# A change to a kernel

A Trainium2 kernel in Tile. Each change is traced through the code before it is run; then its result is given, and at the end why.

## The inputs

From the reference program:

~~~python
kernel_name = 'mk_flamingo_gated_d1_seqx_r8_ee8ec2'
~~~

The reference program's inputs, by name, type and shape:

~~~text
x: float32 [32, 128, 128]
ctx_1024: float32 [32, 128, 128]
g_xattn: float32 [1]
g_ffn: float32 [1]
L0_xattn_Wqkv: float32 [128, 384]
L0_xattn_bqkv: float32 [384]
L0_xattn_Wqkv_aux: float32 [128, 384]
L0_xattn_bqkv_aux: float32 [384]
L0_xattn_Wo: float32 [128, 128]
L0_xattn_bo: float32 [128]
L0_xattn_g: float32 [16]
L0_ffn_gate_w: float32 [64, 128]
L0_ffn_gate_bias: float32 [64]
L0_ffn_We_gate: float32 [64, 128, 64]
L0_ffn_We_up: float32 [64, 128, 64]
L0_ffn_We_down: float32 [64, 64, 128]
L0_ffn_Ws_gate: float32 [128, 64]
L0_ffn_Ws_up: float32 [128, 64]
L0_ffn_Ws_down: float32 [64, 128]
~~~

## The kernel

This version passes the check below.

~~~python
import math
from contextlib import ExitStack
import concourse.bass as bass
import concourse.tile as tile
from concourse import mybir
from concourse.bass import IndirectOffsetOnAxis, ds, ts
from concourse.masks import make_identity
from concourse._compat import with_exitstack
F32 = mybir.dt.float32
I32 = mybir.dt.int32
U32 = mybir.dt.uint32
AF = mybir.ActivationFunctionType
ALU = mybir.AluOpType
AX = mybir.AxisListType
PSUM = bass.MemoryType.PSUM
P = 128
H = 16
DH = 8
SLOT = 32
MX = 2 * DH
BG = 4
E = 64
F = 64
NPAIR = E // 2
PQ = 2
ROUNDS = (3, 3)
QT = 4
NG, TG, TOPK = 8, 4, 8
ROUTE_SCALE = 2.5
BIG = 3.0e38
EPS = 1e-5
ROUND = 12582912.0
AFTER = mybir.DependencyInfo(mybir.DependencyClass.Sync, mybir.DependencyReason.DATA)
@with_exitstack
def gated_block_kernel(
    ctx: ExitStack,
    tc: tile.TileContext,
    x: bass.AP,
    ctx_1024: bass.AP,
    g_xattn: bass.AP,
    g_ffn: bass.AP,
    Wqkv: bass.AP,
    bqkv: bass.AP,
    Wqkv_aux: bass.AP,
    bqkv_aux: bass.AP,
    Wo: bass.AP,
    bo: bass.AP,
    g_head: bass.AP,
    gate_w: bass.AP,
    gate_bias: bass.AP,
    We_gate: bass.AP,
    We_up: bass.AP,
    We_down: bass.AP,
    Ws_gate: bass.AP,
    Ws_up: bass.AP,
    Ws_down: bass.AP,
    out: bass.AP,
):
    nc = tc.nc
    B, S, D = x.shape
    NBLK = B // BG
    TB = BG * S
    const = ctx.enter_context(tc.tile_pool(name="const", bufs=1))
    keep = ctx.enter_context(tc.tile_pool(name="keep", bufs=1))
    dram = ctx.enter_context(tc.tile_pool(name="dram", bufs=1, space=bass.MemoryType.DRAM))
    ictx = ExitStack()
    init = ictx.enter_context(tc.tile_pool(name="init", bufs=1))
    x_sb = []
    for bg in range(NBLK):
        t = keep.tile([P, BG, D], F32, tag=f"x{bg}", name=f"x{bg}")
        x_sb.append(t)
        nc.sync.dma_start(out=t, in_=x[bg * BG : (bg + 1) * BG].rearrange("b t d -> t b d"))
    wqkv_sb = const.tile([P, 3 * D], F32, name="wqkv_sb")
    nc.scalar.dma_start(out=wqkv_sb, in_=Wqkv)
    wqkva_sb = const.tile([P, 3 * D], F32, name="wqkva_sb")
    nc.scalar.dma_start(out=wqkva_sb, in_=Wqkv_aux)
    wo_sb = const.tile([P, D], F32, name="wo_sb")
    for r in range(2):
        for g in range(4):
            p0, h0 = r * 64 + g * MX, g * SLOT + r * MX
            nc.scalar.dma_start(out=wo_sb[p0 : p0 + MX, :], in_=Wo[h0 : h0 + MX, :])
    gw_sb = init.tile([E, D], F32, name="gw_sb")
    nc.scalar.dma_start(out=gw_sb, in_=gate_w)
    brow = init.tile([1, 2, 3 * D], F32, name="brow")
    nc.scalar.dma_start(out=brow[:, 0, :], in_=bqkv.unsqueeze(0))
    nc.scalar.dma_start(out=brow[:, 1, :], in_=bqkv_aux.unsqueeze(0))
    def load_rows(src, n, name, pool=const):
        t = pool.tile([P, n], F32, name=name)
        nc.scalar.dma_start(out=t, in_=src.partition_broadcast(P))
        return t
    gx = load_rows(g_xattn, 1, "gx", init)
    gf = load_rows(g_ffn, 1, "gf", init)
    gh = load_rows(g_head, H, "gh", init)
    bv_bc = load_rows(bqkv[2 * D : 3 * D], D, "bv_bc", init)
    bva_bc = load_rows(bqkv_aux[2 * D : 3 * D], D, "bva_bc", init)
    bo_bc = load_rows(bo, D, "bo_bc", init)
    gb_bc = load_rows(gate_bias, E, "gb_bc")
    wgu_sb = keep.tile([P, 2, E, F], F32, name="wgu_sb")
    wsgu_sb = keep.tile([P, 2, F], F32, name="wsgu_sb")
    wsd_sb = keep.tile([F, D], F32, name="wsd_sb")
    def load_expert_weights(step):
        e0, e1 = step * E // NBLK, (step + 1) * E // NBLK
        for n, w in enumerate((We_gate, We_up)):
            nc.sync.dma_start(
                out=wgu_sb[:, n, e0:e1, :], in_=w[e0:e1].rearrange("e d f -> d e f")
            )
        if step == 0:
            nc.sync.dma_start(out=wsgu_sb[:, 0, :], in_=Ws_gate)
            nc.sync.dma_start(out=wsgu_sb[:, 1, :], in_=Ws_up)
            nc.sync.dma_start(out=wsd_sb, in_=Ws_down)
    NT = [-(-(n * TB * TOPK // P + E - 1) // QT) * QT for n in ROUNDS]
    xslot = [dram.tile([n * P, D], F32, tag=f"xs{c}", name=f"xslot{c}") for c, n in enumerate(NT)]
    yslot = [dram.tile([n * P, D], F32, tag=f"ys{c}", name=f"yslot{c}") for c, n in enumerate(NT)]
    NSP = sum(ROUNDS)
    zero = keep.tile([P, 8 * D], F32, name="zero")
    nc.gpsimd.memset(zero, 0.0)
    def clear_slots():
        for c, n in enumerate(NT):
            rows = xslot[c].rearrange("(a p r) d -> a p (r d)", p=P, r=8)
            for a in range(n // 8):
                nc.sync.dma_start(out=rows[a], in_=zero)
                yield
    ident = const.tile([P, P], F32, name="ident")
    make_identity(nc, ident)
    one = init.tile([1, 1], F32, name="one")
    nc.gpsimd.memset(one, 1.0)
    eps_t = const.tile([P, 1], F32, name="eps_t")
    nc.gpsimd.memset(eps_t, EPS)
    mhalf = const.tile([P, BG], F32, name="mhalf")
    nc.gpsimd.memset(mhalf, -0.5)
    lower = const.tile([P, NG, NG], F32, name="lower")
    nc.gpsimd.memset(lower, 1.0)
    nc.gpsimd.affine_select(
        out=lower,
        in_=lower,
        compare_op=ALU.is_gt,
        fill=0.0,
        base=0,
        pattern=[[1, NG], [-1, NG]],
        channel_multiplier=0,
    )
    ones = const.tile([P, P], F32, name="ones")
    nc.gpsimd.memset(ones, 1.0)
    before = const.tile([P, P], F32, name="before")
    nc.gpsimd.affine_select(
        out=before,
        in_=ones,
        compare_op=ALU.is_gt,
        fill=0.0,
        base=0,
        pattern=[[1, P]],
        channel_multiplier=-1,
    )
    number = const.tile([P, E], F32, name="number")
    nc.gpsimd.iota(
        number, [[1, E]], base=0, channel_multiplier=0, allow_small_or_imprecise_dtypes=True
    )
    tcol = const.tile([P, 2], F32, name="tcol")
    nc.gpsimd.iota(
        tcol, [[P, 2]], base=0, channel_multiplier=1, allow_small_or_imprecise_dtypes=True
    )
    tgx = const.tile([P, 1], F32, name="tgx")
    nc.scalar.activation(tgx, gx, AF.Tanh)
    tgf = const.tile([P, 1], F32, name="tgf")
    nc.scalar.activation(tgf, gf, AF.Tanh)
    gcoef = init.tile([P, 2, H], F32, name="gcoef")
    nc.scalar.activation(gcoef[:, 1, :], gh, AF.Sigmoid)
    nc.vector.tensor_scalar(gcoef[:, 0, :], gcoef[:, 1, :], -1.0, 1.0, ALU.mult, ALU.add)
    wv_sb = const.tile([P, 2, D], F32, name="wv_sb")
    for kind, w in enumerate((wqkv_sb, wqkva_sb)):
        nc.vector.tensor_tensor(
            wv_sb[:, kind].rearrange("p (h e) -> p h e", e=DH),
            w[:, 2 * D : 3 * D].rearrange("p (h e) -> p h e", e=DH),
            gcoef[:, kind, :].unsqueeze(2).to_broadcast([P, H, DH]),
            ALU.mult,
        )
    nc.vector.tensor_scalar(wo_sb, wo_sb, tgx, None, ALU.mult)
    cv = init.tile([P, 2, 2, 4, MX], F32, name="cv")
    for kind, bias in enumerate((bv_bc, bva_bc)):
        for r in range(2):
            nc.vector.tensor_tensor(
                cv[:, kind, r].rearrange("p g (j e) -> p g j e", e=DH),
                bias.rearrange("p (g r j e) -> p r g j e", r=2, j=2, e=DH)[:, r],
                gcoef[:, kind, :]
                .rearrange("p (g r j) -> p r g j", r=2, j=2)[:, r]
                .unsqueeze(3)
                .to_broadcast([P, 4, 2, DH]),
                ALU.mult,
            )
    cvs = init.tile([P, D], F32, name="cvs")
    nc.vector.tensor_tensor(
        cvs,
        cv[:, 0].rearrange("p r g e -> p (r g e)"),
        cv[:, 1].rearrange("p r g e -> p (r g e)"),
        ALU.add,
    )
    wpad = const.tile([P, 3, 2, 4, SLOT], F32, name="wpad")
    nc.gpsimd.memset(wpad, 0.0)
    bpad = init.tile([1, 3, 2, 4, SLOT], F32, name="bpad")
    nc.gpsimd.memset(bpad, 0.0)
    nc.gpsimd.memset(bpad[:, 1:3, :, :, MX : MX + 1], 1.0)
    for n, (w, br, off) in enumerate(((wqkv_sb, 0, 0), (wqkv_sb, 0, D), (wqkva_sb, 1, D))):
        nc.vector.tensor_copy(
            wpad[:, n, :, :, 0:MX],
            w[:, off : off + D].rearrange("p (g r e) -> p r g e", r=2, e=MX),
        )
        nc.vector.tensor_copy(
            bpad[:, n, :, :, 0:MX],
            brow[:, br, off : off + D].rearrange("p (g r e) -> p r g e", r=2, e=MX),
        )
    blk = init.tile([P, H, DH], F32, name="blk")
    nc.gpsimd.memset(blk, 1.0)
    for base, step, mult in ((0, -DH, 1), (DH - 1, DH, -1)):
        nc.gpsimd.affine_select(
            out=blk,
            in_=blk,
            compare_op=ALU.is_ge,
            fill=0.0,
            base=base,
            pattern=[[step, H], [0, DH]],
            channel_multiplier=mult,
        )
    mask = const.tile([P, 4], F32, name="mask")
    nc.vector.tensor_reduce(
        mask, blk[:, :, 0].rearrange("p (g j) -> p j g", j=4), AX.X, ALU.add
    )
    bcol = const.tile([P, 3, 2], F32, name="bcol")
    gwT = const.tile([P, E], F32, name="gwT")
    tgbo = const.tile([P, D], F32, name="tgbo")
    with tc.tile_pool(name="ps_init", bufs=1, space=PSUM) as psi:
        bps = psi.tile([P, 6], F32, name="bps")
        for n in range(3):
            for r in range(2):
                nc.tensor.matmul(
                    bps[:, n * 2 + r : n * 2 + r + 1],
                    bpad[:, n, r].rearrange("p g e -> p (g e)"),
                    one,
                    start=True,
                    stop=True,
                )
        nc.vector.tensor_copy(bcol.rearrange("p n r -> p (n r)"), bps)
        gps = psi.tile([P, E], F32, name="gps")
        nc.tensor.transpose(gps, gw_sb, ident[:E, :E])
        nc.vector.tensor_copy(gwT, gps)
        cps = psi.tile([P, D], F32, name="cps")
        nc.tensor.transpose(cps, cvs, ident)
        cvT = init.tile([P, D], F32, name="cvT")
        nc.vector.tensor_copy(cvT, cps)
        bops = psi.tile([P, D], F32, name="bops")
        nc.tensor.matmul(bops, cvT, wo_sb, start=True, stop=True)
        nc.vector.scalar_tensor_tensor(tgbo, bo_bc, tgx, bops, ALU.mult, ALU.add)
    ictx.close()
    def ln_stats(pool, src, mv):
        st = pool.tile([P, nc.vector.BN_STATS_DIM], F32, tag="bnst", name="bnst", bufs=4)
        nc.vector.bn_stats(st, src)
        nc.vector.bn_aggr(mv, st)
    def norm_scales(mv, rs, pool):
        nc.gpsimd.tensor_scalar(rs, mv[:, :, 1], EPS, None, ALU.add)
        nc.gpsimd.tensor_tensor(rs, rs, mhalf, ALU.pow)
        mr = pool.tile([P, BG], F32, tag="mr", name="mr")
        nc.vector.scalar_tensor_tensor(mr, mv[:, :, 0], -1.0, rs, ALU.mult, ALU.mult)
        return mr
    mv2 = [keep.tile([P, BG, 2], F32, tag=f"mv2_{i}", name=f"mv2_{i}") for i in range(NBLK)]
    xT = {t: keep.tile([P, TB], F32, tag=f"xT{t}", name=f"xT{t}") for t in range(NSP, NBLK)}
    xT_dram = [dram.tile([P, TB], F32, tag=f"xd{t}", name=f"xT_dram{t}") for t in range(NSP)]
    w_dram = {
        t: dram.tile([E, TB], F32, tag=f"wd{t}", name=f"w_dram{t}") for t in range(NSP, NBLK)
    }
    place, table, state = [], [], []
    for c, n in enumerate(ROUNDS):
        place.append(keep.tile([P, n * BG, TOPK], U32, name=f"place{c}"))
        table.append(keep.tile([1, 2, P], I32, name=f"table{c}"))
        state.append(
            {
                k: keep.tile([P, w], F32, tag=f"st_{k}", name=f"{k}{c}")
                for k, w in (("cnt", E), ("tiles", E), ("off", E), ("used", 1), ("owner", 2 * E))
            }
        )
    key_dram = [dram.tile([P, 2, BG, E], F32, tag=f"kd{t}", name=f"key_dram{t}") for t in range(NSP)]
    tops = [keep.tile([P, BG, TOPK], F32, tag=f"tops{t}", name=f"tops{t}") for t in range(NSP)]
    scatters = [[] for _ in ROUNDS]
    V = nc.vector
    def route(t, rt, bank):
        def new(shape, tag):
            return rt.tile([P, *shape], F32, tag=tag, name=f"{tag}_{t}")
        rs = new([BG], "rs2")
        mr = norm_scales(mv2[t], rs, rt)
        xn = rt.tile([P, BG, D], F32, tag="xn2", name=f"xn2_{t}", bufs=2)
        yield
        for i in range(BG):
            nc.scalar.activation(
                xn[:, i, :],
                x_sb[t][:, i, :],
                AF.Identity,
                scale=rs[:, i : i + 1],
                bias=mr[:, i : i + 1],
            )
        yield
        tp = bank(f"xtp{t}")
        for i in range(BG):
            nc.tensor.transpose(tp[:, ts(i, P)], xn[:, i, :], ident)
        xt = xT[t] if t >= NSP else new([TB], "xt")
        nc.scalar.copy(xt, tp)
        if t < NSP:
            nc.sync.dma_start(out=xT_dram[t], in_=xt)
        yield
        lg = bank(f"lg{t}")
        for i in range(BG):
            nc.tensor.matmul(lg[:, ts(i, E)], xt[:, ts(i, P)], gwT, start=True, stop=True)
        s = new([BG, E], "sc")
        sf = s.rearrange("p t e -> p (t e)")
        nc.scalar.activation(sf, lg[:, 0 : BG * E], AF.Exp, scale=-1.0)
        V.tensor_scalar(sf, sf, 1.0, None, ALU.add)
        V.reciprocal(sf, sf)
        yield
        sb = new([BG, E], "sb")
        V.tensor_tensor(sb, s, gb_bc.unsqueeze(1).to_broadcast([P, BG, E]), ALU.add)
        v = sb.rearrange("p t (g m) -> p (t g) m", g=NG)
        G = BG * NG
        hi, lo = new([G, 4], "hi4"), new([G, 4], "lo4")
        V.tensor_tensor(hi, v[:, :, 0:4], v[:, :, 4:8], ALU.max)
        V.tensor_tensor(lo, v[:, :, 0:4], v[:, :, 4:8], ALU.min)
        for m in (2, 1):
            h2, l2, mn = new([G, m], f"hi{m}"), new([G, m], f"lo{m}"), new([G, m], f"mn{m}")
            V.tensor_tensor(mn, hi[:, :, 0:m], hi[:, :, m : 2 * m], ALU.min)
            V.tensor_tensor(l2, lo[:, :, 0:m], lo[:, :, m : 2 * m], ALU.max)
            V.tensor_tensor(h2, hi[:, :, 0:m], hi[:, :, m : 2 * m], ALU.max)
            V.tensor_tensor(l2, l2, mn, ALU.max)
            hi, lo = h2, l2
        gs = new([BG, NG], "gs")
        V.tensor_tensor(gs.rearrange("p t g -> p (t g)"), hi[:, :, 0], lo[:, :, 0], ALU.add)
        yield
        other = gs.unsqueeze(2).to_broadcast([P, BG, NG, NG])
        own = gs.unsqueeze(3).to_broadcast([P, BG, NG, NG])
        gt, eq = new([BG, NG, NG], "gt"), new([BG, NG, NG], "eq")
        V.tensor_tensor(gt, other, own, ALU.is_gt)
        V.tensor_tensor(eq, other, own, ALU.is_equal)
        V.tensor_tensor(eq, eq, lower.unsqueeze(1).to_broadcast([P, BG, NG, NG]), ALU.mult)
        V.tensor_tensor(gt, gt, eq, ALU.add)
        gm = new([G], "gm")
        V.tensor_reduce(gm, gt.rearrange("p t i j -> p (t i) j"), AX.X, ALU.add)
        V.tensor_scalar(gm, gm, float(TG), None, ALU.is_lt)
        pen = new([G], "pen")
        V.tensor_scalar(pen, gm, BIG, -BIG, ALU.mult, ALU.add)
        yield
        mkg = sb.rearrange("p t (g m) -> p (t g) m", g=NG)
        V.tensor_tensor(mkg, v, gm.unsqueeze(2).to_broadcast([P, G, E // NG]), ALU.mult)
        V.tensor_tensor(mkg, mkg, pen.unsqueeze(2).to_broadcast([P, G, E // NG]), ALU.add)
        rp = new([BG, E], "rp")
        for i in range(BG):
            top = rt.tile([P, TOPK], F32, tag="top", name=f"top{t}_{i}", bufs=4)
            V.max(top, sb[:, i, :])
            V.match_replace(rp[:, i, :], top, sb[:, i, :], -3.3e38)
        sel = rp
        V.tensor_tensor(sel, rp, sb, ALU.not_equal)
        yield
        both = new([2, BG, E], "both")
        tw = both[:, 1]
        V.tensor_tensor(tw, sel, s, ALU.mult)
        den = new([BG], "den")
        V.tensor_reduce(den, tw, AX.X, ALU.add)
        V.tensor_scalar(den, den, 1e-20, None, ALU.add)
        V.reciprocal(den, den)
        V.tensor_tensor(tw, tw, den.unsqueeze(2).to_broadcast([P, BG, E]), ALU.mult)
        if t >= NSP:
            V.tensor_scalar(tw, tw, ROUTE_SCALE, None, ALU.mult)
            yield
            wp = bank(f"wp{t}")
            for i in range(BG):
                nc.tensor.transpose(wp[0:E, ts(i, P)], tw[:, i, :], ident)
            wT = rt.tile([E, TB], F32, tag="wT", name=f"wT{t}")
            nc.scalar.copy(wT, wp[0:E, :])
            nc.sync.dma_start(out=w_dram[t], in_=wT)
            return
        c = 0
        while t >= sum(ROUNDS[: c + 1]):
            c += 1
        t0 = sum(ROUNDS[:c])
        st = state[c]
        if t == t0:
            for k in st:
                nc.gpsimd.memset(st[k], 0.0)
        pf = new([BG, E], "pf")
        nc.gpsimd.tensor_copy(pf[:, 0], sel[:, 0])
        for i in range(1, BG):
            nc.gpsimd.tensor_tensor(pf[:, i], pf[:, i - 1], sel[:, i], ALU.add)
        yield
        pp = bank(f"pos{t}")[:, 0 : (BG + 1) * E].rearrange("p (t e) -> p t e", e=E)
        nc.tensor.matmul(pp[:, 0:BG], before, sel, start=True, stop=False)
        nc.tensor.matmul(pp[:, 1:BG], ones, pf[:, 0 : BG - 1], start=False, stop=True)
        nc.tensor.matmul(pp[:, BG], ones, pf[:, BG - 1], start=True, stop=True)
        nxt, up, more = new([E], "nxt"), new([E], "up"), new([E], "more")
        V.tensor_tensor(nxt, pp[:, BG], st["cnt"], ALU.add)
        V.tensor_scalar(up, nxt, 1.0 / P, 0.5 - 0.5 / P, ALU.mult, ALU.add)
        V.tensor_scalar(up, up, ROUND, None, ALU.add)
        V.tensor_scalar(up, up, ROUND, None, ALU.subtract)
        V.tensor_tensor(more, up, st["tiles"], ALU.subtract)
        end, base = new([E], "end"), new([E], "base")
        V.tensor_tensor_scan(end, ones[:, 0:E], more, st["used"], ALU.mult, ALU.add)
        V.tensor_tensor(base, end, more, ALU.subtract)
        offn, thr, shift, diff = (new([E], k) for k in ("offn", "thr", "shift", "diff"))
        V.tensor_tensor(offn, base, st["tiles"], ALU.subtract)
        V.tensor_scalar(offn, offn, float(P), None, ALU.mult)
        V.scalar_tensor_tensor(thr, st["tiles"], float(P), st["cnt"], ALU.mult, ALU.subtract)
        V.tensor_tensor(shift, st["cnt"], offn, ALU.add)
        V.tensor_tensor(diff, st["off"], offn, ALU.subtract)
        def every(a):
            return a.unsqueeze(1).to_broadcast([P, BG, E])
        key, low = both[:, 0], new([BG, E], "low")
        V.tensor_tensor(low, pp[:, 0:BG], every(thr), ALU.is_lt)
        V.tensor_tensor(key, pp[:, 0:BG], every(shift), ALU.add)
        yield
        V.tensor_tensor(low, low, every(diff), ALU.mult)
        V.tensor_tensor(key, key, low, ALU.add)
        V.scalar_tensor_tensor(key, key, 1.0, sel, ALU.add, ALU.mult)
        for i in range(BG):
            V.max(tops[t][:, i, :], key[:, i, :])
        nc.sync.dma_start(out=key_dram[t], in_=both)
        i0 = (t - t0) * BG
        V.tensor_scalar(place[c][:, i0 : i0 + BG, :], tops[t], -1.0, None, ALU.add)
        yield
        V.scalar_tensor_tensor(diff, more, 0.0, diff, ALU.is_gt, ALU.mult)
        V.tensor_tensor(st["off"], st["off"], diff, ALU.subtract)
        V.tensor_copy(st["cnt"], nxt)
        V.tensor_copy(st["tiles"], up)
        V.tensor_copy(st["used"], end[:, E - 1 : E])
        own = st["owner"]
        for n in range(2):
            o = own[:, ts(n, E)]
            V.scalar_tensor_tensor(o, base, tcol[:, n : n + 1], o, ALU.is_le, ALU.add)
            V.scalar_tensor_tensor(o, end, tcol[:, n : n + 1], o, ALU.is_gt, ALU.add)
        for i in range(BG):
            for r in range(TOPK):
                k = nc.gpsimd.indirect_dma_start(
                    out=xslot[c],
                    out_offset=IndirectOffsetOnAxis(ap=place[c][:, i0 + i, r : r + 1], axis=0),
                    in_=xn[:, i, :],
                    in_offset=None,
                ).ins
                tc.declare_no_dep(k, group=f"scatter{c}", reason="a slot holds one token")
                tc.add_to_no_dep_group(f"scatter{c}", k)
                scatters[c].append(k.name)
            yield
        if t + 1 == t0 + ROUNDS[c]:
            owner = new([2, E], "ownr")
            V.scalar_tensor_tensor(
                owner,
                own.rearrange("p (n e) -> p n e", e=E),
                float(ROUNDS[c]),
                number.unsqueeze(1).to_broadcast([P, 2, E]),
                ALU.subtract,
                ALU.mult,
            )
            oc = new([2], "oc")
            V.tensor_reduce(oc, owner, AX.X, ALU.add)
            orow = bank(f"orow{c}")
            for n in range(2):
                nc.tensor.matmul(
                    orow[0:1, ts(n, P)], oc[:, n : n + 1], ident, start=True, stop=True
                )
            V.tensor_copy(table[c].rearrange("p n e -> p (n e)"), orow[0:1, 0 : 2 * P])
    with ExitStack() as actx:
        fix = actx.enter_context(tc.tile_pool(name="fix", bufs=1))
        lp = actx.enter_context(tc.tile_pool(name="lp", bufs=2))
        work = actx.enter_context(tc.tile_pool(name="work", bufs=2))
        ps_s = actx.enter_context(tc.tile_pool(name="ps_s", bufs=3, space=PSUM))
        ps_m = actx.enter_context(tc.tile_pool(name="ps_m", bufs=2, space=PSUM))
        vpads = [
            [fix.tile([P, BG, 4, 4, SLOT], F32, tag=f"v{n}_{kind}", name=f"v{n}_{kind}") for kind in range(2)]
            for n in range(2)
        ]
        for pair in vpads:
            for t in pair:
                nc.gpsimd.memset(t, 0.0)
                tv = t.rearrange("p i g (r j) e -> p (i g r) j e", j=2)
                for j in range(2):
                    nc.gpsimd.memset(tv[:, :, j, MX + j : MX + j + 1], 1.0)
        nmpads = [fix.tile([P, 4, 4, SLOT], F32, tag=f"nm{n}", name=f"nm{n}") for n in range(3)]
        for t in nmpads:
            nc.gpsimd.memset(t, 0.0)
        def bank(name):
            return ps_m.tile([P, 512], F32, tag="m", name=name)
        def banks(name):
            return ps_s.tile([P, 2, 512], F32, tag="s", name=name)
        groups = {}
        bd_of = {}
        def prepare(bg):
            ctx_sb = lp.tile([P, BG, D], F32, tag="ctx", name=f"ctx{bg}")
            nc.sync.dma_start(
                out=ctx_sb, in_=ctx_1024[bg * BG : (bg + 1) * BG].rearrange("b t d -> t b d")
            )
            load_expert_weights(bg)
            mv = lp.tile([P, BG, 2], F32, tag="mv", name=f"mv{bg}")
            rs = lp.tile([P, BG], F32, tag="rs", name=f"rs{bg}")
            for i in range(BG):
                ln_stats(work, x_sb[bg][:, i, :], mv[:, i, :])
                if i == 1:
                    yield
            mr = norm_scales(mv, rs, lp)
            xn = lp.tile([P, BG, D], F32, tag="xn", name=f"xn{bg}", bufs=1)
            for i in range(BG):
                nc.scalar.activation(
                    xn[:, i, :],
                    x_sb[bg][:, i, :],
                    AF.Identity,
                    scale=rs[:, i : i + 1],
                    bias=mr[:, i : i + 1],
                )
            yield
            srcT = lp.tile([P, 2, TB], F32, tag="srcT", name=f"srcT{bg}", bufs=1)
            for n, src in enumerate((xn, ctx_sb)):
                tp = bank(f"tp{bg}_{n}")
                for i in range(BG):
                    nc.tensor.transpose(tp[:, ts(i, P)], src[:, i, :], ident)
                nc.scalar.copy(srcT[:, n], tp)
                if n == 0:
                    nc.gpsimd.tensor_tensor(
                        x_sb[bg], x_sb[bg], tgbo.unsqueeze(1).to_broadcast([P, BG, D]), ALU.add
                    )
                yield
            qkk = [
                lp.tile([P, 2, TB], F32, tag=f"qk{n}", name=f"qk{bg}_{n}") for n in range(3)
            ]
            for n, kind in enumerate((0, 0, 1)):
                for r in range(2):
                    pp = bank(f"pp{bg}_{n}_{r}")
                    nc.tensor.matmul(
                        pp,
                        wpad[:, n, r].rearrange("p g e -> p (g e)"),
                        srcT[:, kind],
                        start=True,
                        stop=True,
                    )
                    nc.scalar.activation(
                        qkk[n][:, r], pp, AF.Identity, bias=bcol[:, n, r : r + 1]
                    )
                    yield
            vs = vpads[bg % 2]
            for kind in range(2):
                vp = bank(f"vp{bg}_{kind}")
                for i in range(BG):
                    nc.tensor.matmul(
                        vp[:, ts(i, D)],
                        srcT[:, kind, ts(i, P)],
                        wv_sb[:, kind],
                        start=True,
                        stop=True,
                    )
                v4 = vp.rearrange("p (ig r j e) -> p ig r j e", r=2, j=2, e=DH)
                o4 = vs[kind].rearrange("p i g (r j) e -> p (i g) r j e", j=2)
                for j in range(2):
                    nc.scalar.copy(
                        o4[:, :, :, j, j * DH : (j + 1) * DH], v4[:, :, :, j, :]
                    )
                yield
            groups[bg] = (qkk[0], (qkk[1], qkk[2]), vs)
        def block_diagonal(b, n):
            bg, i = divmod(b, BG)
            t = lp.tile([P, 2, 2, S], F32, tag=f"bd{n}", name=f"bd{b}_{n}")
            src = groups[bg][0] if n == 0 else groups[bg][1][n - 1]
            for j in range(2):
                nc.scalar.activation(
                    t[:, :, j, :], src[:, :, ts(i, S)], AF.Copy, scale=mask[:, j : j + 1]
                )
            bd_of[b, n] = t
        def unit_parts(u):
            b, kind = divmod(u, 2)
            bg, i = divmod(b, BG)
            q, ks, vs = groups[bg]
            return b, kind, i, q, ks[kind], vs[kind], bd_of[b, 0], bd_of[b, 1 + kind]
        nm_of = {}
        def scores_max(u):
            b, kind = divmod(u, 2)
            if kind == 0:
                block_diagonal(b, 0)
            block_diagonal(b, 1 + kind)
            b, kind, i, q, k, v, qbd, kbd = unit_parts(u)
            nm = nmpads[u % 3]
            sp = [banks(f"sp{u}_{gp}").rearrange("p g (n s) -> p g n s", s=S) for gp in range(2)]
            for r in range(2):
                for g in range(4):
                    p0 = g * SLOT
                    nc.tensor.matmul(
                        sp[g // 2][:, g % 2, 2 * r : 2 * r + 2, :],
                        q[p0 : p0 + MX, r, ts(i, S)],
                        kbd[p0 : p0 + MX, r],
                        start=True,
                        stop=True,
                    )
            for gp in range(2):
                nc.vector.tensor_reduce(
                    nm[:, :, 2 * gp : 2 * gp + 2, MX].rearrange("p b g -> p g b"),
                    sp[gp],
                    AX.X,
                    ALU.max,
                    negate=True,
                )
            nm_of[u] = nm
        qa_of = {}
        def queries(u):
            b, kind, i, q, k, v, qbd, kbd = unit_parts(u)
            nm = nm_of.pop(u)
            nt = bank(f"nt{u}")
            for n in range(4):
                nc.tensor.transpose(
                    nt[:, ts(n, S)], nm[:, n].rearrange("p g e -> p (g e)"), ident
                )
            qa = work.tile([P, 2, 2, S], F32, tag="qa", name=f"qa{u}")
            nc.vector.tensor_tensor(
                qa,
                nt.rearrange("p (r j s) -> p r j s", r=2, j=2),
                qbd,
                ALU.add,
            )
            qa_of[u] = qa
        p_of = {}
        def softmax(u):
            b, kind, i, q, k, v, qbd, kbd = unit_parts(u)
            qa = qa_of.pop(u)
            pt = [
                work.tile([P, 2, 4, S], F32, tag="pt", name=f"pt{u}_{gp}", bufs=3)
                for gp in range(2)
            ]
            st = [banks(f"st{u}_{gp}").rearrange("p g (n s) -> p g n s", s=S) for gp in range(2)]
            for r in range(2):
                for g in range(4):
                    p0 = g * SLOT
                    nc.tensor.matmul(
                        st[g // 2][:, g % 2, 2 * r : 2 * r + 2, :],
                        k[p0 : p0 + MX + 1, r, ts(i, S)],
                        qa[p0 : p0 + MX + 1, r],
                        start=True,
                        stop=True,
                    )
            for gp in range(2):
                nc.scalar.activation(
                    pt[gp], st[gp], AF.Exp, scale=1.0 / math.sqrt(DH)
                )
            p_of[u] = pt
        osb_of = {}
        def values(u):
            b, kind, i, q, k, v, qbd, kbd = unit_parts(u)
            pt = p_of.pop(u)
            op = bank(f"op{u}").rearrange("p (n s) -> p n s", s=S)
            for r in range(2):
                for j in range(2):
                    for g in range(4):
                        nc.tensor.matmul(
                            op[g * SLOT : (g + 1) * SLOT, r],
                            v[:, i, g, 2 * r + j, :],
                            pt[g // 2][:, g % 2, 2 * r + j, :],
                            start=j == 0,
                            stop=j == 1,
                        )
            if kind == 0:
                osb_of[b] = work.tile([P, 4, S], F32, tag="osb", name=f"osb{b}")
            nc.scalar.copy(osb_of[b][:, 2 * kind : 2 * kind + 2, :], op[:, 0:2])
            return osb_of.pop(b) if kind else None
        def divide(b, osb):
            ot = bank(f"ot{b}")
            for n in range(4):
                nc.tensor.transpose(ot[:, ts(n, S)], osb[:, n, :], ident)
            oh = ot.rearrange("p (n e) -> p n e", e=SLOT)
            rd = work.tile([P, H, 2], F32, tag="rd", name=f"rd{b}")
            nc.vector.reciprocal(rd, oh[:, :, MX : MX + 2])
            at = work.tile([P, H, 2, DH], F32, tag="at", name=f"at{b}")
            nc.vector.tensor_tensor(
                at,
                oh[:, :, 0:MX].rearrange("p n (j e) -> p n j e", e=DH),
                rd.unsqueeze(3).to_broadcast([P, H, 2, DH]),
                ALU.mult,
            )
            mix = work.tile([P, D], F32, tag="mix", name=f"mix{b}")
            af = at.rearrange("p n j e -> p (n j e)")
            nc.gpsimd.tensor_tensor(mix, af[:, 0:D], af[:, D : 2 * D], ALU.add)
            return mix
        def project(b, mix):
            bg, i = divmod(b, BG)
            mt = bank(f"mt{b}")
            nc.tensor.transpose(mt[:, 0:S], mix, ident)
            msb = work.tile([P, S], F32, tag="msb", name=f"msb{b}")
            nc.scalar.copy(msb, mt[:, 0:S])
            yp = bank(f"yp{b}")
            nc.tensor.matmul(yp[:, 0:D], msb, wo_sb, start=True, stop=True)
            nc.vector.tensor_tensor(
                x_sb[bg][:, i, :], yp[:, 0:D], x_sb[bg][:, i, :], ALU.add
            )
            ln_stats(work, x_sb[bg][:, i, :], mv2[bg][:, i, :])
        for _ in prepare(0):
            pass
        NU = 2 * B
        steps = iter(())
        got, mixed = None, None
        rt = actx.enter_context(tc.tile_pool(name="rt", bufs=1))
        clear = clear_slots()
        for _ in range(4):
            next(clear)
        routing = iter(())
        routed = 0
        for u in range(NU + 4):
            if u % (2 * BG) == 0 and u // (2 * BG) + 1 < NBLK:
                steps = prepare(u // (2 * BG) + 1)
            if 0 <= u - 1 < NU:
                queries(u - 1)
            if u < NU:
                scores_max(u)
            if mixed is not None:
                project(*mixed)
                mixed = None
            if got is not None:
                mixed = (got[0], divide(*got))
                got = None
            next(steps, None)
            if 0 <= u - 1 < NU:
                softmax(u - 1)
            next(steps, None)
            if 0 <= u - 2 < NU:
                osb = values(u - 2)
                if osb is not None:
                    got = ((u - 2) // 2, osb)
            if u % (2 * BG) == 2 * BG - 1:
                for _ in steps:
                    pass
            next(clear, None)
            for _ in range(2):
                if next(routing, routing) is routing and routed + 1 < NBLK:
                    if u >= 2 * BG * (routed + 1) + 3:
                        routing = route(routed, rt, bank)
                        routed += 1
        for _ in clear:
            pass
        for _ in routing:
            pass
        assert got is None
        if mixed is not None:
            project(*mixed)
    with ExitStack() as mctx:
        fix = mctx.enter_context(tc.tile_pool(name="mfix", bufs=1))
        rt = mctx.enter_context(tc.tile_pool(name="rt2", bufs=1))
        hp = mctx.enter_context(tc.tile_pool(name="hp", bufs=2))
        ps_x = mctx.enter_context(tc.tile_pool(name="ps_x", bufs=1, space=PSUM))
        ps_g = mctx.enter_context(tc.tile_pool(name="ps_g", bufs=2, space=PSUM))
        ps_h = mctx.enter_context(tc.tile_pool(name="ps_h", bufs=1, space=PSUM))
        ps_y = mctx.enter_context(tc.tile_pool(name="ps_y", bufs=1, space=PSUM))
        ps_d = mctx.enter_context(tc.tile_pool(name="ps_d", bufs=1, space=PSUM))
        def bank(name):
            return ps_x.tile([P, 512], F32, tag="x", name=name)
        wd_sb = fix.tile([F, E, D], F32, name="wd_sb")
        wp_sb = fix.tile([P, NPAIR, D], F32, name="wp_sb")
        for e0 in range(0, E, 16):
            nc.scalar.dma_start(
                out=wd_sb[:, e0 : e0 + 16, :],
                in_=We_down[e0 : e0 + 16].rearrange("e f d -> f e d"),
            )
        for e0 in range(0, E, 16):
            nc.scalar.dma_start(
                out=wp_sb[:, e0 // 2 : e0 // 2 + 8, :],
                in_=We_down[e0 : e0 + 16].rearrange("(p e) f d -> (e f) p d", e=2),
            )
        rscale = fix.tile([P, 1], F32, name="rscale")
        V.tensor_scalar(rscale, tgf, ROUTE_SCALE, None, ALU.mult)
        def experts(name, xt, wgu, wd):
            gu = ps_g.tile([P, QT, 2, F], F32, tag="g", name=f"gu{name}")
            for n in range(QT):
                nc.tensor.matmul(
                    gu[:, n],
                    xt[:, n, :],
                    wgu[n],
                    start=True,
                    stop=True,
                )
            h = hp.tile([P, QT, F], F32, tag="h", name=f"h{name}")
            nc.scalar.activation(h, gu[:, :, 0, :], AF.Silu)
            V.tensor_tensor(h, h, gu[:, :, 1, :], ALU.mult)
            yield
            ht = ps_h.tile([P, 512], F32, tag="h", name=f"ht{name}")
            for n in range(QT):
                nc.tensor.transpose(ht[0:F, ts(n, P)], h[:, n, :], ident)
            hts = hp.tile([F, 512], F32, tag="hts", name=f"hts{name}")
            V.tensor_copy(hts, ht[0:F, :])
            yield
            y = ps_y.tile([P, QT * D], F32, tag="y", name=f"y{name}")
            for n in range(QT):
                nc.tensor.matmul(
                    y[:, ts(n, D)], hts[:, ts(n, P)], wd[n], start=True, stop=True
                )
            return y
        def shared(t):
            xt = hp.tile([P, TB], F32, tag="xst", name=f"xst{t}", bufs=1)
            nc.sync.dma_start(out=xt, in_=xT_dram[t])
            yield
            yield
            yield
            y = yield from experts(
                f"s{t}",
                xt.rearrange("p (t s) -> p t s", s=P),
                [wsgu_sb] * BG,
                [wsd_sb] * BG,
            )
            xs = x_sb[t].rearrange("p t d -> p (t d)")
            V.scalar_tensor_tensor(xs, y, tgf, xs, ALU.mult, ALU.add)
        def quad(c, q):
            xq = hp.tile([P, QT, D], F32, tag="xq", name=f"xq{c}_{q}", bufs=3)
            k = nc.sync.dma_start(
                out=xq,
                in_=xslot[c][q * QT * P : (q + 1) * QT * P].rearrange("(t p) d -> p t d", p=P),
            ).ins
            for name in scatters[c]:
                tc.add_manual_dep(k, name, AFTER)
            yield
            yield
            yield
            tp = ps_x.tile([P, 512], F32, tag="x", name=f"xq{c}_{q}t")
            for n in range(QT):
                nc.tensor.transpose(tp[:, ts(n, P)], xq[:, n, :], ident)
            xt = hp.tile([P, QT, P], F32, tag="xqt", name=f"xqt{c}_{q}")
            nc.scalar.copy(xt.rearrange("p n s -> p (n s)"), tp)
            e = []
            for n in range(QT):
                a, b = divmod(q * QT + n, P)
                e.append(
                    nc.tensor.value_load(table[c][0:1, a, b : b + 1], min_val=0, max_val=E - 1)
                )
            yield
            y = yield from experts(
                f"{c}_{q}",
                xt,
                [wgu_sb[:, :, ds(v, 1), :].rearrange("p a o f -> p a (o f)") for v in e],
                [wd_sb[:, ds(v, 1)].rearrange("p o d -> p (o d)") for v in e],
            )
            ysb = hp.tile([P, QT, D], F32, tag="ysb", name=f"ysb{c}_{q}", bufs=2)
            nc.scalar.copy(ysb.rearrange("p t d -> p (t d)"), y)
            nc.scalar.dma_start(
                out=yslot[c][q * QT * P : (q + 1) * QT * P].rearrange("(t p) d -> p t d", p=P),
                in_=ysb,
            )
        keys = {}
        def combine(c, i):
            t, n = divmod(sum(ROUNDS[:c]) * BG + i, BG)
            if n == 0:
                keys[t] = hp.tile([P, 2, BG, E], F32, tag="key", name=f"key{t}")
                nc.sync.dma_start(out=keys[t], in_=key_dram[t])
            yg = hp.tile([P, TOPK, D], F32, tag="yg", name=f"yg{c}_{i}", bufs=4)
            for r in range(TOPK):
                nc.gpsimd.indirect_dma_start(
                    out=yg[:, r, :],
                    out_offset=None,
                    in_=yslot[c],
                    in_offset=IndirectOffsetOnAxis(ap=place[c][:, i, r : r + 1], axis=0),
                )
            m = hp.tile([P, TOPK, E], F32, tag="m", name=f"m{c}_{i}", bufs=1)
            sh = hp.tile([P, TOPK], F32, tag="sh", name=f"sh{c}_{i}", bufs=5)
            V.tensor_tensor(
                m,
                keys[t][:, 0, n].unsqueeze(1).to_broadcast([P, TOPK, E]),
                tops[t][:, n, :].unsqueeze(2).to_broadcast([P, TOPK, E]),
                ALU.is_equal,
            )
            V.tensor_tensor(
                m, m, keys[t][:, 1, n].unsqueeze(1).to_broadcast([P, TOPK, E]), ALU.mult
            )
            V.tensor_reduce(sh, m, AX.X, ALU.add)
            V.tensor_scalar(sh, sh, rscale, None, ALU.mult)
            yield
            V.tensor_tensor(yg, yg, sh.unsqueeze(2).to_broadcast([P, TOPK, D]), ALU.mult)
            w = TOPK // 2
            while w:
                V.tensor_tensor(yg[:, 0:w], yg[:, 0:w], yg[:, w : 2 * w], ALU.add)
                w //= 2
            ob = hp.tile([P, D], F32, tag="ob", name=f"ob{c}_{i}", bufs=3)
            V.tensor_tensor(ob, yg[:, 0, :], x_sb[t][:, n, :], ALU.add)
            nc.sync.dma_start(out=out[t * BG + n], in_=ob)
        def every_combine(c):
            live = []
            for i in range(ROUNDS[c] * BG):
                k = combine(c, i)
                next(k)
                live.append(k)
                if len(live) > 3:
                    for _ in live.pop(0):
                        pass
                yield
            for k in live:
                for _ in k:
                    pass
                yield
        def every_quad(c):
            live = []
            todo = [quad(c, q) for q in range(NT[c] // QT)]
            t0 = sum(ROUNDS[:c])
            todo += [shared(t) for t in range(t0, t0 + ROUNDS[c])]
            while live or todo:
                if todo:
                    live.append(todo.pop(0))
                for k in list(live):
                    try:
                        next(k)
                    except StopIteration:
                        live.remove(k)
                yield
        def dense():
            cws = {}
            def load_weights(t, n):
                cw = hp.tile([P, PQ, TB], F32, tag="cw", name=f"cw{t}_{n}", bufs=3)
                rows = w_dram[t].rearrange("(n p e) t -> n e p t", p=PQ, e=2)
                for e in range(2):
                    nc.sync.dma_start(
                        out=cw[e * F : (e + 1) * F], in_=rows[n, e].partition_broadcast(F)
                    )
                cws[t, n] = cw
            def down(t, yp, n, h):
                nc.tensor.matmul(
                    yp,
                    wp_sb[:, n, :] if n < NPAIR else wsd_sb,
                    h if n < NPAIR else h[0:F],
                    start=n == 0,
                    stop=n == NPAIR,
                )
            def finish(t, yp):
                ysb = hp.tile([P, TB], F32, tag="dysb", name=f"dysb{t}", bufs=1)
                nc.scalar.activation(ysb, yp, AF.Identity, scale=tgf)
                yt = bank(f"yt{t}")
                for i in range(BG):
                    nc.tensor.transpose(yt[:, ts(i, P)], ysb[:, ts(i, P)], ident)
                osb = hp.tile([P, BG, D], F32, tag="dosb", name=f"dosb{t}", bufs=1)
                V.tensor_tensor(
                    osb.rearrange("p t d -> p (t d)"),
                    yt,
                    x_sb[t].rearrange("p t d -> p (t d)"),
                    ALU.add,
                )
                nc.sync.dma_start(
                    out=out[t * BG : (t + 1) * BG].rearrange("b t d -> t b d"), in_=osb
                )
            waiting = []
            for t in range(NSP, NBLK):
                yp = ps_d.tile([P, TB], F32, tag="dy", name=f"dy{t}")
                load_weights(t, 0)
                for n in range(NPAIR + 1):
                    m = P if n < NPAIR else F
                    if n % PQ == 0 and n + PQ < NPAIR:
                        load_weights(t, n // PQ + 1)
                    gu = [
                        ps_d.tile([P, TB], F32, tag=f"d{k}", name=f"d{k}{t}_{n}") for k in range(2)
                    ]
                    for k in range(2):
                        lhsT = (
                            wgu_sb[:, k, 2 * n : 2 * n + 2, :].rearrange("p e f -> p (e f)")
                            if n < NPAIR
                            else wsgu_sb[:, k, :]
                        )
                        nc.tensor.matmul(gu[k][0:m], lhsT, xT[t], start=True, stop=True)
                    sg = hp.tile([P, TB], F32, tag="sg", name=f"sg{t}_{n}")
                    nc.scalar.activation(sg[0:m], gu[0][0:m], AF.Silu)
                    if n < NPAIR:
                        V.tensor_tensor(sg, sg, cws[t, n // PQ][:, n % PQ, :], ALU.mult)
                    h = hp.tile([P, TB], F32, tag="dh", name=f"dh{t}_{n}", bufs=2)
                    V.tensor_tensor(h[0:m], gu[1][0:m], sg[0:m], ALU.mult)
                    waiting.append((t, yp, n, h))
                    if len(waiting) > 1:
                        done = waiting.pop(0)
                        down(*done)
                        if done[2] == NPAIR:
                            finish(done[0], done[1])
                    yield
                if t + 1 < NBLK:
                    for done in waiting:
                        down(*done)
                    finish(t, yp)
                    waiting = []
            for done in waiting:
                down(*done)
            finish(done[0], done[1])
        def advance(steps, n=1):
            there = False
            for _ in range(n):
                there = next(steps, steps) is not steps
            return there
        last = route(NBLK - 1, rt, bank)
        pairs = dense()
        for c in range(len(ROUNDS)):
            back = every_combine(c - 1) if c > 0 else iter(())
            for n, _ in enumerate(every_quad(c)):
                advance(last)
                if n % 4 == 0:
                    advance(pairs)
                if n % 3 == 2:
                    advance(back)
            for _ in back:
                pass
        back = every_combine(len(ROUNDS) - 1)
        while advance(pairs, 3) | advance(back):
            pass
_INS = [
    "x",
    "ctx_1024",
    "g_xattn",
    "g_ffn",
    "L0_xattn_Wqkv",
    "L0_xattn_bqkv",
    "L0_xattn_Wqkv_aux",
    "L0_xattn_bqkv_aux",
    "L0_xattn_Wo",
    "L0_xattn_bo",
    "L0_xattn_g",
    "L0_ffn_gate_w",
    "L0_ffn_gate_bias",
    "L0_ffn_We_gate",
    "L0_ffn_We_up",
    "L0_ffn_We_down",
    "L0_ffn_Ws_gate",
    "L0_ffn_Ws_up",
    "L0_ffn_Ws_down",
]
_OUTS = [((32, 128, 128), "float32")]
def kernel(**inputs):
    import numpy as _np
    import concourse.bacc as _bacc
    import concourse.tile as _tile
    from concourse import mybir as _mybir
    from concourse.bass_utils import run_bass_kernel_spmd as _run
    nc = _bacc.Bacc("TRN2", target_bir_lowering=False, num_devices=1)
    arrays, args = {}, []
    for name in _INS:
        a = _np.ascontiguousarray(inputs[name])
        arrays[f"in_{name}_dram"] = a
        args.append(
            nc.dram_tensor(
                f"in_{name}_dram", a.shape, _mybir.dt.from_np(a.dtype), kind="ExternalInput"
            ).ap()
        )
    for i, (shape, dtype) in enumerate(_OUTS):
        dt = _mybir.dt.from_np(_np.dtype(dtype))
        args.append(nc.dram_tensor(f"out_{i}_dram", shape, dt, kind="ExternalOutput").ap())
    with _tile.TileContext(nc) as tc:
        gated_block_kernel(tc, *args)
    r = _run(nc, [arrays], core_ids=[0])
    got = tuple(r.results[0][f"out_{i}_dram"] for i in range(len(_OUTS)))
    return got[0]
~~~

## The check

Each version is built for the chip and then run in the instruction-level simulator with its race detector on. The run must end, and the outputs must be finite and agree with the reference within bounds. A version can fail by a data race, a semaphore race, a deadlock, NaN or inf, wrong values, a read of memory that it has not written, or a refusal by the build. The simulator fills memory that was never written with NaN and refuses most reads of bytes that still belong to an earlier tile. Tile gives a tile its slot at its first write; tiles of one tag take their slots in the order in which the code first writes them, while other ready work may be reordered; a deadlock over slots is found when the kernel is built.

## Change 1, to the kernel above

~~~diff
--- before.py
+++ after.py
@@ -23,13 +23,19 @@
 F = 64
 NPAIR = E // 2
 PQ = 2
-ROUNDS = (3, 3)
+ROUNDS = (4, 3)
 QT = 4
 NG, TG, TOPK = 8, 4, 8
 ROUTE_SCALE = 2.5
 BIG = 3.0e38
 EPS = 1e-5
 ROUND = 12582912.0
+ORDERED = {
+    mybir.EngineType.PE,
+    mybir.EngineType.Activation,
+    mybir.EngineType.DVE,
+    mybir.EngineType.SP,
+}
 AFTER = mybir.DependencyInfo(mybir.DependencyClass.Sync, mybir.DependencyReason.DATA)
 @with_exitstack
 def gated_block_kernel(
@@ -279,6 +285,11 @@
     key_dram = [dram.tile([P, 2, BG, E], F32, tag=f"kd{t}", name=f"key_dram{t}") for t in range(NSP)]
     tops = [keep.tile([P, BG, TOPK], F32, tag=f"tops{t}", name=f"tops{t}") for t in range(NSP)]
     scatters = [[] for _ in ROUNDS]
+    to_scatter = []
+    def scatter_some(n):
+        for _ in range(min(n, len(to_scatter))):
+            f, *a = to_scatter.pop(0)
+            f(*a)
     V = nc.vector
     def route(t, rt, bank):
         def new(shape, tag):
@@ -381,9 +392,9 @@
             for k in st:
                 nc.gpsimd.memset(st[k], 0.0)
         pf = new([BG, E], "pf")
-        nc.gpsimd.tensor_copy(pf[:, 0], sel[:, 0])
+        V.tensor_copy(pf[:, 0], sel[:, 0])
         for i in range(1, BG):
-            nc.gpsimd.tensor_tensor(pf[:, i], pf[:, i - 1], sel[:, i], ALU.add)
+            V.tensor_tensor(pf[:, i], pf[:, i - 1], sel[:, i], ALU.add)
         yield
         pp = bank(f"pos{t}")[:, 0 : (BG + 1) * E].rearrange("p (t e) -> p t e", e=E)
         nc.tensor.matmul(pp[:, 0:BG], before, sel, start=True, stop=False)
@@ -429,18 +440,18 @@
             o = own[:, ts(n, E)]
             V.scalar_tensor_tensor(o, base, tcol[:, n : n + 1], o, ALU.is_le, ALU.add)
             V.scalar_tensor_tensor(o, end, tcol[:, n : n + 1], o, ALU.is_gt, ALU.add)
-        for i in range(BG):
-            for r in range(TOPK):
-                k = nc.gpsimd.indirect_dma_start(
-                    out=xslot[c],
-                    out_offset=IndirectOffsetOnAxis(ap=place[c][:, i0 + i, r : r + 1], axis=0),
-                    in_=xn[:, i, :],
-                    in_offset=None,
-                ).ins
-                tc.declare_no_dep(k, group=f"scatter{c}", reason="a slot holds one token")
-                tc.add_to_no_dep_group(f"scatter{c}", k)
-                scatters[c].append(k.name)
-            yield
+        def scatter(i, r):
+            k = nc.gpsimd.indirect_dma_start(
+                out=xslot[c],
+                out_offset=IndirectOffsetOnAxis(ap=place[c][:, i0 + i, r : r + 1], axis=0),
+                in_=xn[:, i, :],
+                in_offset=None,
+            ).ins
+            tc.declare_no_dep(k, group=f"scatter{c}", reason="a slot holds one token")
+            tc.add_to_no_dep_group(f"scatter{c}", k)
+            scatters[c].append(k.name)
+        to_scatter.extend((scatter, i, r) for i in range(BG) for r in range(TOPK))
+        yield
         if t + 1 == t0 + ROUNDS[c]:
             owner = new([2, E], "ownr")
             V.scalar_tensor_tensor(
@@ -514,7 +525,7 @@
                     nc.tensor.transpose(tp[:, ts(i, P)], src[:, i, :], ident)
                 nc.scalar.copy(srcT[:, n], tp)
                 if n == 0:
-                    nc.gpsimd.tensor_tensor(
+                    nc.vector.tensor_tensor(
                         x_sb[bg], x_sb[bg], tgbo.unsqueeze(1).to_broadcast([P, BG, D]), ALU.add
                     )
                 yield
@@ -670,34 +681,37 @@
                 rd.unsqueeze(3).to_broadcast([P, H, 2, DH]),
                 ALU.mult,
             )
-            mix = work.tile([P, D], F32, tag="mix", name=f"mix{b}")
-            af = at.rearrange("p n j e -> p (n j e)")
-            nc.gpsimd.tensor_tensor(mix, af[:, 0:D], af[:, D : 2 * D], ALU.add)
-            return mix
-        def project(b, mix):
-            bg, i = divmod(b, BG)
+            return at.rearrange("p n j e -> p (n j e)")
+        def mix(b, af):
             mt = bank(f"mt{b}")
-            nc.tensor.transpose(mt[:, 0:S], mix, ident)
+            for kind in range(2):
+                nc.tensor.matmul(
+                    mt[:, 0:S], af[:, ts(kind, D)], ident, start=kind == 0, stop=kind == 1
+                )
             msb = work.tile([P, S], F32, tag="msb", name=f"msb{b}")
             nc.scalar.copy(msb, mt[:, 0:S])
+            return msb
+        def project(b, msb):
+            bg, i = divmod(b, BG)
             yp = bank(f"yp{b}")
             nc.tensor.matmul(yp[:, 0:D], msb, wo_sb, start=True, stop=True)
             nc.vector.tensor_tensor(
                 x_sb[bg][:, i, :], yp[:, 0:D], x_sb[bg][:, i, :], ALU.add
             )
             ln_stats(work, x_sb[bg][:, i, :], mv2[bg][:, i, :])
+        actx.enter_context(tc.manual_schedule(engines=ORDERED))
         for _ in prepare(0):
             pass
         NU = 2 * B
         steps = iter(())
-        got, mixed = None, None
+        got, divided, mixed = None, None, None
         rt = actx.enter_context(tc.tile_pool(name="rt", bufs=1))
         clear = clear_slots()
         for _ in range(4):
             next(clear)
         routing = iter(())
         routed = 0
-        for u in range(NU + 4):
+        for u in range(NU + 5):
             if u % (2 * BG) == 0 and u // (2 * BG) + 1 < NBLK:
                 steps = prepare(u // (2 * BG) + 1)
             if 0 <= u - 1 < NU:
@@ -707,8 +721,11 @@
             if mixed is not None:
                 project(*mixed)
                 mixed = None
+            if divided is not None:
+                mixed = (divided[0], mix(*divided))
+                divided = None
             if got is not None:
-                mixed = (got[0], divide(*got))
+                divided = (got[0], divide(*got))
                 got = None
             next(steps, None)
             if 0 <= u - 1 < NU:
@@ -722,18 +739,18 @@
                 for _ in steps:
                     pass
             next(clear, None)
+            scatter_some(4)
             for _ in range(2):
                 if next(routing, routing) is routing and routed + 1 < NBLK:
-                    if u >= 2 * BG * (routed + 1) + 3:
+                    if u >= 2 * BG * (routed + 1) + 4:
                         routing = route(routed, rt, bank)
                         routed += 1
         for _ in clear:
             pass
         for _ in routing:
             pass
-        assert got is None
-        if mixed is not None:
-            project(*mixed)
+        scatter_some(len(to_scatter))
+        assert got is None and divided is None and mixed is None
     with ExitStack() as mctx:
         fix = mctx.enter_context(tc.tile_pool(name="mfix", bufs=1))
         rt = mctx.enter_context(tc.tile_pool(name="rt2", bufs=1))
@@ -976,6 +993,7 @@
             for _ in range(n):
                 there = next(steps, steps) is not steps
             return there
+        mctx.enter_context(tc.manual_schedule(engines=ORDERED))
         last = route(NBLK - 1, rt, bank)
         pairs = dense()
         for c in range(len(ROUNDS)):
~~~

### Trace

1. The diff, hunk by hunk.
   - `ROUNDS = (4, 3)`: NSP goes from 6 to 7. This reaches `NT`, `xslot`, `yslot`, `place`, `table`, `tops`, `key_dram`, `xT`, `w_dram`, `clear_slots` and `dense`. `ORDERED` is new.
   - `to_scatter` and `scatter_some` are new: a queue of scatters kept outside `route`.
   - `pf` moves from GpSimd to `V`.
   - The scatter loop becomes a closure, queued and followed by one `yield`.
   - The `x_sb` + `tgbo` add moves to VectorE.
   - `mix` becomes two accumulating matmuls into a "m" bank; the `mix` tag disappears.
   - `manual_schedule` is entered in both phases.
   - The loop runs to `NU + 5`, a `divided` stage is added, the route start becomes `+ 4`, and `scatter_some(4)` is called per trip.

2. Sizes. Round 0: 4·512·8/128 = 128, plus 63 is 191, rounded up to 192 tiles; round 1 keeps 160. `table` holds 2·128 = 256 entries, and `tcol` covers 256 tiles. The largest key is at most 24576, exact in fp32. `xslot0` has 192/8 = 24 clears. `owner` subtracts `float(ROUNDS[c])`, now 4: over four blocks each expert contributes 1 per block, plus 1 for a tile it owns, so the difference still marks ownership. The sizes agree.

3. Is `mv2[0]` complete before route 0 reads it? Unit 7 passes `values` at u=9, `divide` at u=10, `mix` at u=11 and `project` at u=12. Route 0 starts at the end of u=12 because `u >= 2 * BG * (routed + 1) + 4`. Route 6 starts at u=60; unit 55 is projected at u=60, earlier in that trip. Unit 63: values 65, divide 66, mix 67, project 68, and the last trip is u=68. The assert holds.

4. Do scatters meet the clears? Four clears precede the loop and one comes per trip, so index 23 is emitted at u=19. Route 0 yields once at u=12 and twice per trip afterwards; the eleventh segment, which queues the scatters, runs at u=17. The first four scatters are emitted at u=18, one trip before the last clear. That clear zeroes rows 23552 to 24575. Block 0 takes at most 32+63 = 95 tiles, rows below 12160. No scattered row is erased, and the places do not overlap.

5. Does `xn` outlive its slot? `xn2` has `bufs=2`. Block 0's 32 scatters go out at u=18..25, four per trip; route 2, which needs the slot again, starts at u=28. The closure holds its own frame's `xn`, `i0` and `c`. The rest is flushed by `scatter_some(len(to_scatter))`, before any `quad`. Closed.

6. `mix`: `af[:, ts(kind, D)]` is [128,128], and the two products with `ident` give the transpose of the sum. `start=kind == 0` opens the only group in that bank; the second matmul adds. In the PSUM page of the Trainium skill, a matmul without first_mm accumulates where the bit is set, which the first one does. The bank is read by `nc.scalar.copy` in the same function. `pf` and the `x_sb` add are fp32 SBUF operands starting at partition 0, legal on VectorE.

7. Slot waits under a fixed engine order. The tightest tag is "pt", `bufs=3`, two tiles per unit. At trip u, `pt{u-1}_1` needs a slot held by unit u-2, whose readers in `values(u - 2)` are emitted later. That Exp sits on ScalarE; the readers sit on TensorE after the `st` matmuls and at most one `prepare` segment. That segment takes at most one "m" bank, and `op` takes the next; both reuse banks whose ScalarE or VectorE readers precede the Exp. TensorE therefore reaches `values(u - 2)`, provided the order is per engine, as the argument `engines=` suggests. Other "m" and "s" banks are consumed in the segment that fills them.

8. Who now writes what `dense` reads? `xT` and `w_dram` exist for `range(NSP, NBLK)`, which was {6, 7} and is now {7}. The attention loop starts a route only while `routed + 1 < NBLK`, so it traces routes 0..6. Previously block 6 was among those: `xT[6]` and `w_dram[6]` were written before the second phase, and `dense` began with t=6 while `last = route(NBLK - 1, rt, bank)` ran ahead of its t=7.

9. The first trip of the second phase. With c=0 and n=0, `advance(last)` runs only route 7's first segment: `norm_scales` and the `xn` allocation, up to the first `yield`. Then `if n % 4 == 0: advance(pairs)` enters `dense` at t=7:
   - `load_weights(t, 0)` issues DMAs from `w_dram[7]`.
   - `load_weights(t, n // PQ + 1)` issues another pair of them.
   - `nc.tensor.matmul(gu[k][0:m], lhsT, xT[t], ...)` reads `xT[7]`.

10. When are those bytes written? `nc.scalar.copy(xt, tp)` for `xT[7]` is in route 7's third segment, at n=2. `nc.sync.dma_start(out=w_dram[t], in_=wT)` follows eight yields: seven common ones and the one in the `t >= NSP` branch. It is traced in the ninth segment, at n=8. By then `pairs` has been advanced at n=0 and n=4, with reads of both tensors.

11. Could dependency tracking put the write first? Dependencies follow traced order: the read comes first, so the later write becomes a WAR successor. `manual_schedule` on SP and TensorE also holds the traced order. No other line writes `xT[7]` or `w_dram[7]`; both are the only tiles of their tags. The read meets bytes never written, on every schedule. The build might stop earlier, since a slot comes at first write and that write follows the reader; the printed lines do not settle that form.

12. Weighing. The attention pipeline, scatter queue, clears and mix change hold up as far as the lines go. The certain fault is in the unchanged `dense` interleaving: raising NSP to 7 removes the block whose route had already finished. The first dense trip should read `xT[7]` and `w_dram[7]` before either has a writer. The forecast is a read of unwritten memory, with a build-time slot deadlock as the lesser alternative.

Verdict before the run: it reads memory that it has not written, or goes out of bounds (chance of passing: 4 in 100).

### Result

The version read memory that it had not written, or went out of bounds.

~~~text
RuntimeError: Attempt to read data for sbuf tensor xT7_214 (id: 61) accessed memory that's uninitialized
~~~

## Trying a fix

Steps 8 to 10 found this fault: `xT7_214` in the message is `xT[7]`, read by `dense` before route 7 writes it. A repair must hold `pairs` back until `last` is exhausted, which covers `w_dram[7]` as well and keeps `ROUNDS = (4, 3)`.

~~~diff
--- before.py
+++ after.py
@@ -1000,6 +1000,6 @@
             back = every_combine(c - 1) if c > 0 else iter(())
             for n, _ in enumerate(every_quad(c)):
-                advance(last)
-                if n % 4 == 0:
+                pending = advance(last)
+                if n % 4 == 0 and not pending:
                     advance(pairs)
                 if n % 3 == 2:
~~~

Route 7 yields eight times and ends at n=8, where `advance(last)` returns False; `dense` first runs there, after the writes of `xT[7]` and `w_dram[7]`. Its later start shifts the dense steps under the fixed engine orders. The `cw` loads still precede their uses by two dense steps, and the single `xst` slot is handed on without an evident cycle. A fault in the scatter queue or the attention phase could still be hidden, but none is visible. Chance of passing: 85 in 100.

The patched version passed the check.

The run confirms that `dense` may start at n=8; the patched version was not run on a chip. The patch cures the fault and adds no unneeded order. It gives up the overlap of two dense steps, n=0 and n=4, with route 7. The forecast's "precede their uses by two dense steps" fails for `load_weights(t, 0)`, whose tile is used in the same dense step. No other place needs mending.

## Why change 1 failed

The deciding rule comes from the code and message: a tile's producer must be traced before its reader. In the passing kernel NSP was 6, so `dense` spent its first 33 steps on t=6, whose route had finished in the attention phase, while `last` ran ahead of t=7.

A chip, not run, would be harmed: no write precedes the reads, so block 7's first expert pair would use stale bytes of `xT[7]`, and its first four pairs, covered by the two `load_weights` calls at n=0, stale routing weights.

The trace in hindsight. The forecast was right. Steps 8 to 10 decided it, and their counts hold on recount.

Step 7 rested on a guess, "provided the order is per engine". Step 11 left a build refusal open. The result closes that doubt: the build produced a program and the simulator stopped at the read. The pass of the patched version, with attention and scatter lines unchanged, also supports steps 3 to 7 in the simulator. The early `w_dram[7]` read, named alongside, is absent from the patched version, because the same condition delays it to n=8, after the write traced earlier in that trip.

To carry over. When a constant moves the split between two paths, recheck any interleaved generators: list which block the consumer takes first, and count the producer's yields up to each write against the trip of the first read.
